# A change to a kernel

A Trainium2 kernel in Tile for eight cores. Each change is traced through the code before it is run; then its result is given, and at the end why.

## The inputs

From the reference program:

~~~python
kernel_name = 'mk_decoder_preln_d1_seqx_r8_586054'
~~~

The reference program's inputs, by name, type and shape, before any split over the cores:

~~~text
x: bfloat16 [1, 1024, 128]
ctx_1024: bfloat16 [1, 6404, 128]
L0_attn_W_dq: bfloat16 [128, 32]
L0_attn_W_uq: bfloat16 [32, 128]
L0_attn_W_dkv: bfloat16 [128, 32]
L0_attn_W_uk: bfloat16 [32, 128]
L0_attn_W_uv: bfloat16 [32, 128]
L0_attn_W_o: bfloat16 [128, 128]
L0_xattn_Wq: bfloat16 [128, 16, 8]
L0_xattn_Wk: bfloat16 [128, 16, 8]
L0_xattn_Wv: bfloat16 [128, 16, 8]
L0_xattn_Wo: bfloat16 [16, 8, 128]
L0_ffn_w_gate: bfloat16 [384, 128]
L0_ffn_w_up: bfloat16 [384, 128]
L0_ffn_w_down: bfloat16 [128, 384]
~~~

## The kernel

This version passes the check below. Parts that the changes do not touch are left out, as marked.

~~~python
import math
import ml_dtypes
import numpy as np
import concourse.bass as bass
from concourse import mybir
F32 = mybir.dt.float32
BF16 = mybir.dt.bfloat16
ALU = mybir.AluOpType
ACTF = mybir.ActivationFunctionType
AX = mybir.AxisListType
NEG = -1.0e30
MAGIC = 1.5 * 2.0**23
def input_shard_spec():
    return {}
def _const_tables():
    p = np.arange(128)
    ident = np.eye(128, dtype=np.float32)
    cent = np.eye(128, dtype=np.float32) - 1.0 / 128.0
    delta32 = np.zeros((128, 2, 4, 16), np.float32)
    e16 = np.zeros((128, 4, 16), np.float32)
    for r in range(128):
        delta32[r, (r % 32) // 16, :, r % 16] = 1.0
        if r % 32 < 16:
            e16[r, :, r % 32] = 1.0
    bd = np.zeros((128, 4), np.float32)
    bd[p, (p // 8) % 4] = 1.0
    ones_row = np.zeros((128, 128), np.float32)
    ones_row[::32, :] = 1.0
    vsel = np.zeros((128, 8), np.float32)
    for r in range(128):
        for g in range(8):
# ... lines 32 to 35 left out
    )
    core = np.zeros((8, 128, 384), np.float32)
    for c in range(8):
        i32 = (p % 32)[:, None]
# ... lines 40 to 45 left out
def kernel(tc, ins, outs):
    nc = tc.nc
    V, A, T, G = nc.vector, nc.scalar, nc.tensor, nc.gpsimd
# ... lines 49 to 57 left out
    PE_DVE = {mybir.EngineType.PE, mybir.EngineType.DVE}
    PAD = {mybir.EngineType.PE, mybir.EngineType.Activation, mybir.EngineType.DVE}
    groups = [list(range(8))]
    PC = 3 * 128 + 3 * 8 * 17
    def sync_after(inst, target):
        tc.add_manual_dep(
            inst.ins,
            target.ins.name,
            mybir.DependencyInfo(mybir.DependencyClass.Sync, mybir.DependencyReason.DATA),
            reason="pair the row tiles",
        )
    with contextlib.ExitStack() as es:
        cp = es.enter_context(tc.sbuf_pool(name="const", bufs=1))
        wp = es.enter_context(tc.sbuf_pool(name="work", bufs=1))
        pp = es.enter_context(tc.sbuf_pool(name="ptile", bufs=6))
        tp2 = es.enter_context(tc.sbuf_pool(name="ctile", bufs=1))
        sp = es.enter_context(tc.psum_pool(name="ps", bufs=3))
        mp = es.enter_context(tc.psum_pool(name="pm", bufs=1))
        A.preload_act_table_set("natural_log_exp_and_others")
        def ps2(dtype=F32, n=1024):
            return sp.tile([128, n], dtype, tag="S", name="S")
        def pm(dtype=F32, n=512):
            return mp.tile([128, n], dtype, tag="M", name="M")
        xr = x.rearrange("(j p) d -> p j d", p=128)
        xt = cp.tile([128, 8, 128], BF16, name="xt")
        nc.sync.dma_start(out=xt[:, 0:4, :], in_=xr[:, 0:4, :])
        xm = cp.tile([128, 128], BF16, name="xm")
        nc.sync.dma_start(
            out=xm[:].rearrange("p (a d) -> p a d", a=1),
            in_=x.rearrange("(i c) d -> i c d", c=8)[:, bass.ds(pid, 1), :],
        )
        tab = cp.tile([128, tab_np.shape[1]], BF16, name="tab")
        nc.scalar.dma_start(out=tab[:, 0:256], in_=tab_d[:, 0:256])
        wd = cp.tile([128, 64], BF16, name="wd")
        nc.scalar.dma_start(out=wd[:, 0:32], in_=ins["L0_attn_W_dq"][:, :])
        nc.scalar.dma_start(out=wd[:, 32:64], in_=ins["L0_attn_W_dkv"][:, :])
        wu = cp.tile([64, 3, 128], BF16, name="wu")
        for k, nm in enumerate(("L0_attn_W_uq", "L0_attn_W_uk", "L0_attn_W_uv")):
            G.dma_start(
                out=wu[:, k, :], in_=ins[nm][:, :].unsqueeze(0).broadcast_to([2, 32, 128])
            )
        ctx_o = cp.tile([128, 8, 128], BF16, name="ctx_o")
        nc.sync.dma_start(
            out=ctx_o[:, 0:6, :].rearrange("p (a c) d -> p a (c d)", a=1),
            in_=ctx[0:6144, :].rearrange("(r p c) d -> p r (c d)", r=8, p=128)[:, bass.ds(pid, 1), :],
        )
        wk = cp.tile([128, 128], BF16, name="wk")
        wv = cp.tile([128, 128], BF16, name="wv")
        nc.sync.dma_start(out=ctx_o[:, 6:8, :], in_=ctx[6144:6400, :].rearrange("(p c) d -> p c d", p=128))
        G.dma_start(out=wk[:], in_=ins["L0_xattn_Wk"].rearrange("d n h -> d (n h)"))
        G.dma_start(out=wv[:], in_=ins["L0_xattn_Wv"].rearrange("d n h -> d (n h)"))
        nc.sync.dma_start(out=xt[:, 4:8, :], in_=xr[:, 4:8, :])
        cm = cp.tile([128, 384], BF16, name="cm")
        nc.sync.dma_start(
            out=cm[:].rearrange("p (a k) -> p a k", a=1),
            in_=core_d[:].rearrange("c p k -> p c k")[:, bass.ds(pid, 1), :],
        )
        nc.sync.dma_start(out=tab[:, 256:], in_=tab_d[:, 256:])
        cf = cp.tile([128, f32_np.shape[1]], F32, name="cf")
        nc.sync.dma_start(out=cf[:], in_=f32_d[:])
        wq = cp.tile([128, 128], BF16, name="wq")
        wo_s = cp.tile([128, 128], BF16, name="wo_s")
        wo_x = cp.tile([128, 128], BF16, name="wo_x")
        ctx_l = cp.tile([4, 128], BF16, name="ctx_l")
        nc.sync.dma_start(out=ctx_l[:], in_=ctx[6400:6404, :])
        nc.sync.dma_start(out=wo_s[:], in_=ins["L0_attn_W_o"][:, :])
        nc.sync.dma_start(out=wq[:], in_=ins["L0_xattn_Wq"].rearrange("d n h -> d (n h)"))
        nc.sync.dma_start(out=wo_x[:], in_=ins["L0_xattn_Wo"].rearrange("n h d -> (n h) d"))
        wg = cp.tile([128, 3, 128], BF16, name="wg")
        nc.sync.dma_start(out=wg[:], in_=ins["L0_ffn_w_gate"].rearrange("(t p) d -> p t d", p=128))
        wup = cp.tile([128, 3, 128], BF16, name="wup")
        nc.sync.dma_start(out=wup[:], in_=ins["L0_ffn_w_up"].rearrange("(t p) d -> p t d", p=128))
        wdn = cp.tile([128, 384], BF16, name="wdn")
        nc.sync.dma_start(out=wdn[:], in_=ins["L0_ffn_w_down"][:, :])
        ident = tab[:, 0:128]
        cent = tab[:, 128:256]
        delta32 = tab[:, 256:384]
        e16 = tab[:, 384:448]
        ones_row = tab[:, 452:580]
        vsel = tab[:, 580:588]
        identf = cf[:, 0:128]
        neg32 = cm[:, 0:256]
        negt = cm[:, 256:384]
        oall = mp.tile([128, 512], F32, tag="O", name="oall")
        wuq4 = cp.tile([64, 4, 4, 4, 8], BF16, name="wuq4")
        L = cp.tile([128, 4, 128], BF16, name="L")
        aT_s = cp.tile([128, 128], BF16, name="aT_s")
        aT_x = cp.tile([128, 128], BF16, name="aT_x")
        wq4 = cp.tile([128, 4, 4, 4, 8], BF16, name="wq4")
        v_self = cp.tile([128, 8, 8, 32], BF16, name="v_self")
        kv_o = cp.tile([128, 2, PC], BF16, name="kv_o")
        kv_c = cp.tile([128, 2 * 128 + 2 * 8 * 17], BF16, name="kv_c")
        kv_all = [cp.tile([128, 8, PC], BF16, name=f"kv_all{k}") for k in range(2)]
        slots = [cp.tile([1, 8, k], F32, name=f"slot{n}") for n, k in enumerate((1, 2, 1, 1))]
        every = cp.tile([128, 8, 128], BF16, name="every")
        ones1 = cp.tile([1, 128], F32, name="ones1")
        inv1 = cp.tile([1, 128], F32, name="inv1")
        floors = cp.tile([1, 4], F32, name="floors")
        warm = cp.tile([128, 1], F32, name="warm")
        pars = [cp.tile([128, k], F32, name=f"par{n}") for n, k in enumerate((1, 2, 1, 1))]
        v_l = cp.tile([128, 8, 32], BF16, name="v_l")
        k_l = cp.tile([128, 32], BF16, name="k_l")
        cl = cp.tile([128, 4, 32], BF16, name="cl")
        qx = cp.tile([128, 2, 256], BF16, name="qx")
        qa = cp.tile([128, 512], BF16, name="qa")
        kmx = cp.tile([128, 6], BF16, name="kmx")
        kmb = cp.tile([128, 4], BF16, name="kmb")
        bnd = cp.tile([128, 2], F32, name="bnd")
        q_st = cp.tile([128, 256], BF16, name="q_st")
        m_st = cp.tile([128, 256], BF16, name="m_st")
        kv_st = cp.tile([128, 2, PC], BF16, name="kv_st")
        mxp = cp.tile([128, 4, 18], F32, name="mxp")
        mxx = cp.tile([128, 4], F32, name="mxx")
        unsafe = cp.tile([1, 1], mybir.dt.int32, name="unsafe")
        cc = es.enter_context(
            tc.collective(
                replica_groups=groups,
                shared_outs=[k[:] for k in kv_all] + [s[:] for s in slots] + [every[:]],
                sems=7,
            )
        )
        pad = es.enter_context(contextlib.ExitStack())
        pad.enter_context(tc.manual_schedule(engines=PAD))
        V.memset(wuq4[:], 0.0)
        V.memset(L[:], 0.0)
        V.memset(aT_s[:], 0.0)
        V.memset(aT_x[:], 0.0)
        V.memset(wq4[:], 0.0)
        V.memset(cl[:], 0.0)
        V.memset(v_l[:], 0.0)
        G.memset(kmb[:], 0.0)
        V.memset(oall[:], 0.0)
        kv_ov = kv_o[:, :, 384:].rearrange("p u (c g k) -> p u c g k", c=3, g=8)
        kv_cv = kv_c[:, 256:].rearrange("p (c g k) -> p c g k", c=2, g=8)
        G.memset(kv_o[:, :, 384:], 1.0)
        G.memset(kv_c[:, 256:], 1.0)
        G.memset(v_self[:], 0.0)
        G.memset(v_self[:, :, :, 16:17], 1.0)
        G.memset(ones1[:], 1.0)
        G.memset(inv1[:], 1.0 / 32767.0)
        G.memset(floors[:], 1e-12)
        G.memset(floors[:, 2:3], 65536.0e-12)
        G.memset(warm[:], 0.0)
        G.partition_all_reduce(warm[:], warm[:], 128, bass.bass_isa.ReduceOp.absmax)
        lnb = cp.tile([128, 2], F32, name="lnb")
        V.memset(lnb[:, 0:1], 1e-5)
        V.memset(lnb[:, 1:2], math.log(8.0**-0.5))
        def ln_stats(tiles, name, scaled=False):
            n = len(tiles)
            st = wp.tile([128, n, 6], F32, name=name + "_st")
            mv = wp.tile([128, n, 2], F32, name=name + "_mv")
            for k, t_ in enumerate(tiles):
                V.bn_stats(out=st[:, k, :], in_=t_)
            for k in range(n):
                V.bn_aggr(out=mv[:, k, :], in_=st[:, k, :])
            r = wp.tile([128, n], F32, name=name + "_r")
            l = wp.tile([128, n], F32, name=name + "_l")
            A.activation(out=l[:], in_=mv[:, :, 1], func=ACTF.Ln, bias=lnb[:, 0:1])
            m = n - 1 if scaled else n
            A.activation(out=r[:, 0:m], in_=l[:, 0:m], func=ACTF.Exp, scale=-0.5)
            if scaled:
                A.activation(out=r[:, m:n], in_=l[:, m:n], func=ACTF.Exp, scale=-0.5, bias=lnb[:, 1:2])
            return mv, r
        xT = wp.tile([128, 9, 128], BF16, name="xT")
        cs = wp.tile([128, 9, 32], F32, name="cs")
        cb = wp.tile([128, 9, 64], BF16, name="cb")
        cT = wp.tile([64, 9, 128], BF16, name="cT")
        kh = wp.tile([128, 1024], BF16, name="kh")
        kl = wp.tile([128, 1024], BF16, name="kl")
        qh = wp.tile([128, 512], BF16, name="qh")
        ql = wp.tile([128, 512], BF16, name="ql")
        wc = wp.tile([128, 2, 64], BF16, name="wc")
        SL = ((0, 5), (5, 9))
        SRC = (
            [xt[:, j, :] for j in range(4)] + [xm[:]],
            [xt[:, j, :] for j in range(4, 8)],
        )
        rst = {}
        def q_stats(half):
            rst[half] = ln_stats(SRC[half], f"ln1{half}", half == 0)[1]
        def q_xT(half):
            s0, s1 = SL[half]
            n = s1 - s0
            pt = ps2(BF16, 2048)
            for k in range(n):
                T.transpose(out=pt[:, 128 * k : 128 * k + 128], in_=SRC[half][k], identity=ident)
            A.copy(out=xT[:, s0:s1, :].rearrange("p j t -> p (j t)"), in_=pt[:, 0 : 128 * n])
        def q_c(half):
            s0, s1 = SL[half]
            pc = ps2()
            for k in range(s1 - s0):
                wsl = slice(0, 32) if s0 + k == 4 else slice(32, 64)
                o_ = pc[:, 32 * k : 32 * k + 32]
                T.matmul(out=o_, lhsT=xT[:, s0 + k, :], rhs=wc[:, 0, wsl], start=True, stop=False)
                T.matmul(out=o_, lhsT=xT[:, s0 + k, :], rhs=wc[:, 1, wsl], start=False, stop=True)
            return pc
        def q_cs(half, pc):
            s0, s1 = SL[half]
            n = s1 - s0
            V.tensor_tensor(
                out=cs[:, s0:s1, :],
                in0=pc[:, 0 : 32 * n].rearrange("p (j k) -> p j k", j=n),
                in1=rst[half][:].unsqueeze(2).broadcast_to([128, n, 32]),
                op=ALU.mult,
            )
            V.tensor_copy(out=cb[:, s0:s1, 0:32], in_=cs[:, s0:s1, :])
            V.tensor_tensor(
                out=cb[:, s0:s1, 32:64], in0=cs[:, s0:s1, :], in1=cb[:, s0:s1, 0:32], op=ALU.subtract
            )
        def q_cT(half):
            s0, s1 = SL[half]
            n = s1 - s0
            pt = ps2(BF16, 2048)
            for k in range(n):
                T.transpose(out=pt[0:64, 128 * k : 128 * k + 128], in_=cb[:, s0 + k, :], identity=ident)
            A.copy(out=cT[:, s0:s1, :].rearrange("p j t -> p (j t)"), in_=pt[0:64, 0 : 128 * n])
        def q_kq(half):
            t0 = 0 if half == 0 else 5
            pq = pm()
            for r in range(4):
                T.matmul(
                    out=pq[:, 0:256].rearrange("p (b r i) -> p r b i", b=4, r=4)[:, r, :, :],
                    lhsT=wuq4[:, r, :, :, :].rearrange("p a b c -> p (a b c)"),
                    rhs=cT[:, 4, 64 * half : 64 * half + 64].rearrange("p (b i) -> p b i", i=16),
                    start=True,
                    stop=True,
                )
            pk = ps2()
            T.matmul(
                out=pk[:, 0:512],
                lhsT=wu[:, 1, :],
                rhs=cT[:, t0 : t0 + 4, :].rearrange("p j t -> p (j t)"),
                start=True,
                stop=True,
            )
            return pq, pk
        def q_kq_copy(half, pq, pk):
            ks = slice(512 * half, 512 * half + 512)
            qs = slice(256 * half, 256 * half + 256)
            A.copy(out=kh[:, ks], in_=pk[:, 0:512])
            V.tensor_copy(out=qh[:, qs], in_=pq[:, 0:256])
            V.tensor_tensor(out=ql[:, qs], in0=pq[:, 0:256], in1=qh[:, qs], op=ALU.subtract)
            V.tensor_tensor(out=kl[:, ks], in0=pk[:, 0:512], in1=kh[:, ks], op=ALU.subtract)
        def q_v(half):
            t0 = 0 if half == 0 else 5
            pv = pm()
            for k in range(4):
                T.matmul(
                    out=pv[:, 128 * k : 128 * k + 128], lhsT=cT[:, t0 + k, :], rhs=wu[:, 2, :], start=True, stop=True
                )
            return pv
        def q_vcopy(half, pv, copy=A.copy):
            copy(
                out=v_self[:, 4 * half : 4 * half + 4, :, 0:16],
                in_=pv[:, 0:512].rearrange("p (j g k) -> p j g k", j=4, g=8),
            )
        mx = wp.tile([128, 2, 4, 4], F32, name="mx")
        mrow = wp.tile([128, 512], BF16, name="mrow")
        deferred = []
        def max_gen(a, u, hps=(0, 1)):
# ... lines 318 to 320 left out
            band = k0 + kn == nk
            pss = {hp: ps2() for hp in hps}
            hgs = [hg for hg in range(4) if hg // 2 in hps]
            qc = slice(128 * a, 128 * a + 128)
            def view(t):
                return t[:].rearrange("p (b k) -> p b k", b=2)[:, :, 0:kn]
            def reduce(hp, src=None):
                return V.tensor_reduce(
                    out=mx[:, u, a, 2 * hp : 2 * hp + 2], in_=view(src or pss[hp]), axis=AX.X, op=ALU.max
                )
            def evacuate(hp):
                t = wp.tile([128, 1024], F32, name=f"mxs{a}{u}{hp}")
                A.copy(out=view(t), in_=view(pss[hp]))
                deferred.append(lambda: reduce(hp, t))
            for step in range(4 if band else 3):
                for hg in hgs:
                    rows = slice(32 * hg, 32 * hg + 32)
                    c0 = 512 * (hg % 2)
                    ps = pss[hg // 2]
                    if step < 3:
                        T.matmul(
                            out=ps[:, c0 : c0 + kn],
                            lhsT=(qh, ql, qh)[step][rows, qc],
                            rhs=(kh, kh, kl)[step][rows, k0 : k0 + kn],
                            start=step == 0,
                            stop=step == 2 and not band,
                        )
                    else:
                        T.matmul(
                            out=ps[:, c0 + kn - 256 : c0 + kn],
                            lhsT=delta32[rows, :],
                            rhs=neg32[rows, :],
                            start=False,
                            stop=True,
                        )
                yield None
            yield reduce, evacuate
        def max_mm(a, u, hps=(0, 1)):
            for r in max_gen(a, u, hps):
                pass
            return r[0]
# ... lines 362 to 377 left out
        def sa_geom(half, jp):
            js = (2 * jp, 2 * jp + 1)
            c0 = [max(64 * j, 256 * half) for j in js]
            w = [256 * (half + 1) - c for c in c0]
            return js, c0, w, (0, w[0])
        def sa_s(half, jp, steps, pss=None, after=None):
            js, c0, w, off = sa_geom(half, jp)
            pss = pss or [ps2(), ps2()]
            for n, j in enumerate(js):
                diag = 64 * j >= 256 * half
                kc = slice(128 * j, 128 * j + 128)
                qc = slice(c0[n], c0[n] + w[n])
                for step in steps:
                    if step == 4 and not diag:
                        continue
                    for hg in range(4):
# ... lines 394 to 396 left out
                        if step < 4:
                            lhsT = (
                                kh[rows, kc] if step in (0, 2) else kl[rows, kc] if step == 1 else ones_row[rows, :]
                            )
                            rhs = (qh, qh, ql, mrow)[step][rows, qc]
                            mm = T.matmul(
# ... lines 403 to 406 left out
                                stop=step == 3 and not diag,
                                skip_group_check=True,
                            )
                        else:
                            mm = T.matmul(
                                out=ps[:, b0 : b0 + 64],
                                lhsT=negt[rows, :],
                                rhs=e16[rows, :],
                                start=False,
                                stop=True,
                                skip_group_check=True,
                            )
                        if after is not None:
# ... lines 420 to 422 left out
        def sa_e(half, jp, pss):
            _, _, w, _ = sa_geom(half, jp)
            pts, acts = [], []
            for hp in range(2):
                pt_ = pp.tile([128, 2, 512], BF16, tag="P", name="P")
# ... lines 428 to 433 left out
                )
                pts.append(pt_)
            return pts, acts
        UNITS = ((0,), (1,), (2,), (3,), (4,), (5,), (6, 7))
        def unit_geom(n):
            js = UNITS[n]
            c0 = [max(64 * j, 256) for j in js]
            w = [512 - c for c in c0]
            return js, c0, w, [sum(w[:k]) for k in range(len(js))]
        def unit_s(n):
            js, c0, w, off = unit_geom(n)
            ps = ps2()
            for hp in range(2):
                if hp == 1:
                    T.drain()
                for k, j in enumerate(js):
                    kc = slice(128 * j, 128 * j + 128)
                    qc = slice(c0[k], c0[k] + w[k])
                    diag = j >= 4
                    for step in range(5 if diag else 4):
                        for b in range(2):
                            hg = 2 * hp + b
                            rows = slice(32 * hg, 32 * hg + 32)
                            b0 = 512 * b + 256 * hp + off[k]
                            if step < 4:
                                T.matmul(
                                    out=ps[:, b0 : b0 + w[k]],
                                    lhsT=(kh[rows, kc], kl[rows, kc], kh[rows, kc], ones_row[rows, :])[step],
                                    rhs=(qh, qh, ql, mrow)[step][rows, qc],
                                    start=step == 0 and k == 0 and hp == 0,
                                    stop=step == 3 and not diag,
                                    skip_group_check=True,
                                )
                            else:
                                T.matmul(
                                    out=ps[:, b0 : b0 + 64],
                                    lhsT=negt[rows, :],
                                    rhs=e16[rows, :],
                                    start=False,
                                    stop=True,
                                    skip_group_check=True,
                                )
            return [ps]
        def unit_e(n, pss):
            _, _, w, _ = unit_geom(n)
            pt_ = pp.tile([128, 2, 512], BF16, tag="P", name="P")
            act = A.activation(
                out=pt_[:].rearrange("p b (h k) -> p b h k", h=2)[:, :, :, 0 : sum(w)],
                in_=pss[0][:].rearrange("p (b h k) -> p b h k", b=2, h=2)[:, :, :, 0 : sum(w)],
                func=ACTF.Exp,
            )
            return [pt_], [act]
        def unit_pv(n, pt_):
            js, c0, w, off = unit_geom(n)
            for k, j in enumerate(js):
                for g in range(8):
# ... lines 490 to 493 left out
                    T.matmul(
                        out=oall[32 * ct : 32 * ct + 32, o0 : o0 + w[k] // 2].rearrange("p (b k) -> p b k", k=32),
                        lhsT=v_self[:, j, g, :],
                        rhs=pt_[:, b, p0 : p0 + w[k]].rearrange("p (b k) -> p b k", k=64)[
                            :, :, 32 * e : 32 * e + 32
                        ],
                        start=False,
                        stop=False,
                        skip_group_check=True,
                    )
        def sa_pv(half, jp, pts, hp, start):
            js, c0, w, off = sa_geom(half, jp)
            for n, j in enumerate(js):
                for ct in range(4):
# ... lines 508 to 510 left out
                    T.matmul(
                        out=oall[32 * ct : 32 * ct + 32, o0 : o0 + w[n] // 2].rearrange("p (b k) -> p b k", k=32),
                        lhsT=v_self[:, j, g, :],
                        rhs=pts[hp][:, b, off[n] : off[n] + w[n]].rearrange("p (b k) -> p b k", k=64)[
                            :, :, 32 * e : 32 * e + 32
                        ],
                        start=(start and n == 0 and hp == 0),
                        stop=False,
                        skip_group_check=True,
                    )
        def attn_t(o_ap, aT, half, name, blocked, copy=None):
            copy = copy or V.tensor_copy
            osb = wp.tile([128, 256], F32, name=name + "_osb")
            if blocked:
                for h in range(2):
                    copy(
                        out=osb[:, 128 * h : 128 * h + 128].rearrange("p (r b i) -> p b r i", r=2, b=4),
                        in_=o_ap[:, 128 * h : 128 * h + 128].rearrange("p (b r i) -> p b r i", r=2, b=4),
                    )
            else:
                copy(out=osb[:], in_=o_ap)
            tp = pm()
            for k in range(4):
                T.transpose(out=tp[0:64, 128 * k : 128 * k + 128], in_=osb[:, 64 * k : 64 * k + 64], identity=identf)
            yield
            tv = tp[0:64, :].rearrange("q (h e c k) -> q h e c k", h=2, e=2, c=4)
            rden = wp.tile([64, 2, 2, 4], F32, name=name + "_rden")
            V.reciprocal(out=rden[:], in_=tv[:, :, :, :, 16])
            av = wp.tile([64, 2, 4, 2, 8], BF16, name=name + "_av")
            for e in range(2):
                V.tensor_tensor(
                    out=av[:, :, :, e, :],
                    in0=tv[:, :, e, :, 8 * e : 8 * e + 8],
                    in1=rden[:, :, e, :].unsqueeze(3).broadcast_to([64, 2, 4, 8]),
                    op=ALU.mult,
                )
            ta = pm(BF16, 1024)
            T.transpose(out=ta[:, 0:64], in_=av[:].rearrange("p a b c d -> p (a b c d)"), identity=ident[0:64, 0:64])
            yield
            copy(out=aT[:, bass.ds(half * 64, 64)], in_=ta[:, 0:64])
        def attn_out(aT, wo, resid, name, res):
            if name == "xa":
                with tc.If(flag[0] > 0):
                    cross_guarded()
            po = pm()
            T.matmul(out=po[:, 0:128], lhsT=aT[:], rhs=wo, start=True, stop=True)
            yield
            xo = wp.tile([128, 128], F32, name=name + "_x")
            V.tensor_tensor(out=xo[:], in0=po[:, 0:128], in1=resid, op=ALU.add)
            res.append(xo)
        def cross_q(x1, half):
            mv2, r2 = ln_stats([x1[:]], f"ln2{half}")
            yield
            xn2 = wp.tile([128, 128], BF16, name=f"xn2{half}")
# ... lines 565 to 570 left out
            xn2T = wp.tile([128, 64], BF16, name=f"xn2T{half}")
            (A.copy if half == 0 else V.tensor_copy)(out=xn2T[:], in_=ta[:, 64 * half : 64 * half + 64])
            pq = pm()
            for r in range(4):
# ... lines 575 to 582 left out
            if half == 0:
                A.activation(out=qx[:, half, :], in_=pq[:, 0:256], func=ACTF.Copy, scale=8.0**-0.5)
            else:
                V.tensor_scalar(
                    out=qx[:, half, :], in0=pq[:, 0:256], scalar1=8.0**-0.5, scalar2=None, op0=ALU.mult
                )
        x1s = []
        def sa_finish(half):
            yield from attn_t(oall[:, 0:256], aT_s, half, f"sa{half}", True, A.copy if half == 0 else None)
            yield from attn_out(aT_s, wo_s[:], xm[:], f"sa{half}", x1s)
            yield from cross_q(x1s[-1], half)
        ctx_t = tp2.tile([128, 1024], BF16, tag="ctxT", name="ctxT")
        def prep_t():
            t1 = pm(BF16, 1024)
            for k in range(8):
                T.transpose(out=t1[:, 128 * k : 128 * k + 128], in_=ctx_o[:, k, :], identity=ident)
            for k in range(2):
                A.copy(out=ctx_t[:, 512 * k : 512 * k + 512], in_=t1[:, 512 * k : 512 * k + 512])
        def prep_k(u, copy=A.copy):
            t2 = oall
            T.matmul(
                out=t2[:, 0:384], lhsT=wk[:], rhs=ctx_t[:, 384 * u : 384 * u + 384], start=True, stop=True
            )
            copy(out=kv_o[:, u, 0:384], in_=t2[:, 0:384])
        def prep_v(u, copy=A.copy):
            t3 = oall
            for k in range(3):
                c = 3 * u + k
# ... lines 611 to 621 left out
        def prep_send(u):
            inc = cc.remote_dma_broadcast_einops(
                kv_all[u][:], kv_o[:, u, :], remote_sem=cc.sems[u], repeat="R p f -> S p R f"
            )
            cc.wait_inc(cc.sems[u], inc, acquire=[kv_all[u][:]])
# ... lines 627 to 659 left out
        def k_of(c):
            if c < 2:
                return kv_c[:, 128 * c : 128 * c + 128]
            u, i = (c - 2) // 24, (c - 2) % 24
            return kv_all[u][:, i // 3, 128 * (i % 3) : 128 * (i % 3) + 128]
        def v_of(c, g):
            if c < 2:
                return kv_cv[:, c, g, :]
            u, i = (c - 2) // 24, (c - 2) % 24
            o = 384 + 136 * (i % 3) + 17 * g
            return kv_all[u][:, i // 3, o : o + 17]
        def cross_s(half, st, after):
            pss = [ps2(), ps2()]
            for n in range(2):
                kc = k_of(2 * st + n)
                for hg in range(4):
                    rows = slice(32 * hg, 32 * hg + 32)
                    b0 = 512 * (hg % 2) + 256 * n
                    mm = T.matmul(
                        out=pss[hg // 2][:, b0 : b0 + 256],
                        lhsT=kc[rows, :],
                        rhs=qx[rows, half, :],
                        start=True,
                        stop=True,
                    )
                    if after is not None:
                        sync_after(mm, after)
                        after = None
            return pss
        def cross_e(pss):
            pts, acts = [], []
            for hp in range(2):
                pt_ = pp.tile([128, 2, 512], BF16, tag="P", name="P")
                acts.append(
                    A.activation(out=pt_[:].rearrange("p a b -> p (a b)"), in_=pss[hp][:], func=ACTF.Exp)
                )
                pts.append(pt_)
            return pts, acts
        def cross_pv(base, st, pts, hp, start):
            for n in range(2):
                for ct in range(4):
                    g = 4 * hp + ct
                    b, e = ct // 2, ct % 2
                    T.matmul(
                        out=oall[32 * ct : 32 * ct + 17, base + 128 * hp : base + 128 * hp + 128],
                        lhsT=v_of(2 * st + n, g),
                        rhs=pts[hp][:, b, 256 * n + 128 * e : 256 * n + 128 * e + 128],
                        start=(start and hp == 0 and n == 0),
                        stop=False,
                        skip_group_check=True,
                    )
        def cross_last(half, base):
            ps = ps2()
            for hg in range(4):
                rows = slice(32 * hg, 32 * hg + 32)
                T.matmul(out=ps[rows, 0:256], lhsT=k_l[rows, :], rhs=qx[rows, half, :], start=True, stop=True)
            last_pv(ps, base)
        def last_pv(ps, base):
            pt_ = pp.tile([128, 2, 512], BF16, tag="P", name="P")
            A.activation(out=pt_[:, 0, 0:256], in_=ps[:, 0:256], func=ACTF.Exp)
            for g in range(8):
                ct, e = g % 4, g % 2
                T.matmul(
                    out=oall[32 * ct : 32 * ct + 32, base + 128 * (g // 4) : base + 128 * (g // 4) + 128],
                    lhsT=v_l[:, g, :],
                    rhs=pt_[:, 0, 128 * e : 128 * e + 128],
                    start=False,
                    stop=True,
                    skip_group_check=True,
                )
        LIMIT = 60.0
        flag = []
        def bound_k(n):
            if n < 4:
                src = kv_all[n // 2][:, 4 * (n % 2) : 4 * (n % 2) + 4, 0:384]
                V.tensor_reduce(out=kmx[:, n : n + 1], in_=src, axis=AX.XY, op=ALU.max, apply_absolute_value=True)
            else:
                for m, src in ((4, kv_c[:, 0:256]), (5, k_l[:])):
                    V.tensor_reduce(
                        out=kmx[:, m : m + 1], in_=src, axis=AX.X, op=ALU.max, apply_absolute_value=True
                    )
# ... lines 741 to 752 left out
            G.partition_all_reduce(bnd[:, 1:2], bnd[:, 0:1], 128, bass.bass_isa.ReduceOp.absmax)
            V.tensor_scalar(out=unsafe[:], in0=bnd[0:1, 1:2], scalar1=LIMIT, scalar2=None, op0=ALU.is_gt)
        def bound_load():
            flag.append(nc.values_load(unsafe[:], min_val=0, max_val=1))
        def cross_guarded():
            qf = qx[:].rearrange("p h q -> p (h q)")
            with tc.For_i(0, 4) as a:
                V.tensor_copy(out=q_st[:, 0:128], in_=qf[:, bass.ds(a * 128, 128)])
                def piece(k_rows, w, n):
                    for hp in range(2):
                        ps = ps2()
                        for e in range(2):
                            rows = slice(64 * hp + 32 * e, 64 * hp + 32 * e + 32)
                            T.matmul(
                                out=ps[:, 512 * e : 512 * e + w],
                                lhsT=q_st[rows, 0:128],
                                rhs=k_rows(rows),
                                start=True,
                                stop=True,
                            )
                        V.tensor_reduce(
                            out=mxp[:, 2 * hp : 2 * hp + 2, n],
                            in_=ps[:].rearrange("p (b k) -> p b k", b=2)[:, :, 0:w],
                            axis=AX.X,
                            op=ALU.max,
                        )
                piece(lambda rows: kv_c[rows, 0:256], 256, slice(0, 1))
                piece(lambda rows: k_l[rows, 0:4], 4, slice(1, 2))
                with tc.For_i(0, 8) as r:
                    for u in range(2):
                        V.tensor_copy(out=kv_st[:, u, :], in_=kv_all[u][:, bass.ds(r, 1), :])
                        piece(lambda rows: kv_st[rows, u, 0:384], 384, bass.ds(r + (2 + 8 * u), 1))
                V.tensor_reduce(out=mxx[:], in_=mxp[:], axis=AX.X, op=ALU.max)
                V.tensor_scalar(
                    out=L[:, 0, :].rearrange("p (h k) -> p h k", k=32)[:, :, 0],
                    in0=mxx[:],
                    scalar1=-1.0,
                    scalar2=None,
                    op0=ALU.mult,
                )
                pmr = pm()
                T.matmul(out=pmr[:, 0:128], lhsT=L[:, 0, :], rhs=ident, start=True, stop=True)
                V.tensor_copy(out=mrow[:, bass.ds(a * 128, 128)], in_=pmr[:, 0:128])
            with tc.For_i(0, 2) as half:
                V.tensor_copy(out=q_st[:], in_=qf[:, bass.ds(half * 256, 256)])
                V.tensor_copy(out=m_st[:], in_=mrow[:, bass.ds(half * 256, 256)])
                def chunk(k_rows, v_cols, start):
                    pss = [ps2(), ps2()]
                    for hg in range(4):
                        rows = slice(32 * hg, 32 * hg + 32)
                        o_ = pss[hg // 2][:, 512 * (hg % 2) : 512 * (hg % 2) + 256]
                        T.matmul(out=o_, lhsT=k_rows(rows), rhs=q_st[rows, :], start=True, stop=False)
                        T.matmul(out=o_, lhsT=ones_row[rows, :], rhs=m_st[rows, :], start=False, stop=True)
                    for hp in range(2):
                        pt_ = pp.tile([128, 2, 512], BF16, tag="P", name="P")
                        A.activation(
                            out=pt_[:, :, 0:256],
                            in_=pss[hp][:].rearrange("p (b k) -> p b k", b=2)[:, :, 0:256],
                            func=ACTF.Exp,
                        )
                        for ct in range(4):
                            T.matmul(
                                out=oall[32 * ct : 32 * ct + 17, 128 * hp : 128 * hp + 128],
                                lhsT=v_cols(4 * hp + ct),
                                rhs=pt_[:, ct // 2, 128 * (ct % 2) : 128 * (ct % 2) + 128],
                                start=start and hp == 0,
                                stop=False,
                                skip_group_check=True,
                            )
                for c in range(2):
                    chunk(lambda rows: k_of(c)[rows, :], lambda g: v_of(c, g), c == 0)
                with tc.For_i(0, 8) as r:
                    for u in range(2):
                        V.tensor_copy(out=kv_st[:, u, :], in_=kv_all[u][:, bass.ds(r, 1), :])
                        for k in range(3):
                            chunk(
                                lambda rows: kv_st[rows, u, 128 * k : 128 * k + 128],
                                lambda g: kv_st[:, u, 384 + 136 * k + 17 * g : 401 + 136 * k + 17 * g],
                                False,
                            )
                ps = ps2()
                for hg in range(4):
                    rows = slice(32 * hg, 32 * hg + 32)
                    T.matmul(out=ps[rows, 0:256], lhsT=k_l[rows, :], rhs=q_st[rows, :], start=True, stop=False)
                    T.matmul(
                        out=ps[rows, 0:256], lhsT=ones_row[rows, 0:32], rhs=m_st[rows, :], start=False, stop=True
                    )
                last_pv(ps, 0)
                for _ in attn_t(oall[:, 0:256], aT_x, half, "xg", False):
                    pass
        BASE = (256, 0)
        def pipeline(steps, bg, pss):
            def s_of(step, after):
                if step[0] == "x":
                    return cross_s(step[1], step[2], after)
                return unit_s(step[1])
            def e_of(step, pss):
                return cross_e(pss) if step[0] == "x" else unit_e(step[1], pss)
            def pv_of(step, pts, hp, first):
                if step[0] == "x":
                    cross_pv(BASE[step[1]], step[2], pts, hp, first)
                elif hp == 0:
                    unit_pv(step[1], pts[0])
            exps = []
            seen = set()
            prev = None
            for i, step in enumerate(steps):
                pts, acts = e_of(step, pss)
                exps += acts
                if i + 1 < len(steps):
                    pss = s_of(steps[i + 1], exps[-2])
                if prev is not None:
                    pv_of(prev[0], prev[1], 1, False)
                first = step[0] == "x" and step[1] not in seen
                if first:
                    seen.add(step[1])
                pv_of(step, pts, 0, first)
                prev = (step, pts)
                for fn in bg.get(i, ()):
                    fn()
            pv_of(prev[0], prev[1], 1, False)
        q_xT(0)
        pw = pm()
        T.matmul(out=pw[:, 0:64], lhsT=cent, rhs=wd[:], start=True, stop=True)
        q_stats(0)
        V.tensor_copy(out=wc[:, 0, :], in_=pw[:, 0:64])
        V.tensor_tensor(out=wc[:, 1, :], in0=pw[:, 0:64], in1=wc[:, 0, :], op=ALU.subtract)
        pc = q_c(0)
        q_cs(0, pc)
        q_cT(0)
        for r in range(4):
            V.tensor_copy(
                out=wuq4[:, r, :, r, :], in_=wu[:, 0, :].rearrange("p (g r d) -> p g r d", g=4, r=4)[:, :, r, :]
            )
        pq, pk = q_kq(0)
        q_stats(1)
        q_kq_copy(0, pq, pk)
        q_xT(1)
        red = max_mm(0, 0)
        pc = q_c(1)
        red(0)
        red(1)
        prep_t()
        red = max_mm(1, 0)
        prep_k(0)
        q_cs(1, pc)
        q_cT(1)
        red(0)
        red(1)
        pq, pk = q_kq(1)
        A.copy(out=kh[:, 512:1024], in_=pk[:, 0:512])
        V.tensor_copy(out=qh[:, 256:512], in_=pq[:, 0:256])
        V.tensor_tensor(out=ql[:, 256:512], in0=pq[:, 0:256], in1=qh[:, 256:512], op=ALU.subtract)
        prep_v(0)
        prep_send(0)
        max_row(0)
        V.tensor_tensor(out=kl[:, 512:1024], in0=pk[:, 0:512], in1=kh[:, 512:1024], op=ALU.subtract)
        for r in range(4):
            G.tensor_copy(
                out=wq4[:, r, :, r, :], in_=wq[:].rearrange("p (g r d) -> p g r d", g=4, r=4)[:, :, r, :]
            )
        ss0 = sa_s(0, 0, range(5))
        prep_k(1, V.tensor_copy)
        p0, _ = sa_e(0, 0, ss0)
        q_vcopy(0, q_v(0), V.tensor_copy)
        prep_v(1, V.tensor_copy)
        prep_send(1)
        ss1 = sa_s(0, 1, range(5))
        p1, _ = sa_e(0, 1, ss1)
        sa_pv(0, 0, p0, 0, True)
        sa_pv(0, 0, p0, 1, True)
        prep_c()
        m20 = max_gen(2, 0)
        next(m20)
        sa_pv(0, 1, p1, 0, False)
        sa_pv(0, 1, p1, 1, False)
        next(m20)
        fin = sa_finish(0)
        next(fin)
        next(m20)
        r20, e20 = next(m20)
        next(fin)
        next(fin)
        e20(0)
        m21 = max_gen(2, 1)
        for _ in range(4):
            next(m21)
        r21, e21 = next(m21)
        next(fin)
        r20(1)
        next(fin)
        next(fin)
        next(fin, None)
        r21(0)
        pss0 = cross_s(0, 0, None)
        r21(1)
        pad.close()
        last = prep_last()
        def dequant(w_ap, name):
            w4 = w_ap.rearrange("p (b k) -> p b k", k=32)
            s = wp.tile([128, 12], F32, name=name + "_s")
            V.tensor_reduce(out=s[:], in_=w4, axis=AX.X, op=ALU.max, apply_absolute_value=True)
            V.tensor_scalar(out=s[:], in0=s[:], scalar1=1.0 / 7.0, scalar2=1e-12, op0=ALU.mult, op1=ALU.max)
            si = wp.tile([128, 12], F32, name=name + "_si")
            V.reciprocal(out=si[:], in_=s[:])
            wn = wp.tile([128, 12, 32], F32, name=name + "_wn")
            V.tensor_tensor(out=wn[:], in0=w4, in1=si[:].unsqueeze(2).broadcast_to([128, 12, 32]), op=ALU.mult)
            V.tensor_scalar(out=wn[:], in0=wn[:], scalar1=MAGIC, scalar2=MAGIC, op0=ALU.add, op1=ALU.subtract)
            V.tensor_scalar(out=wn[:], in0=wn[:], scalar1=-8.0, scalar2=7.0, op0=ALU.max, op1=ALU.min)
            wb = wp.tile([128, 384], BF16, name=name + "_wb")
            V.tensor_tensor(
                out=wb[:].rearrange("p (b k) -> p b k", k=32),
                in0=wn[:],
                in1=s[:].unsqueeze(2).broadcast_to([128, 12, 32]),
                op=ALU.mult,
            )
            wT = cp.tile([128, 384], BF16, name=name + "_wT")
            tp = pm(BF16, 1024)
            for t in range(3):
                T.transpose(out=tp[:, 128 * t : 128 * t + 128], in_=wb[:, 128 * t : 128 * t + 128], identity=ident)
            V.tensor_copy(out=wT[:], in_=tp[:, 0:384])
            return wT
        def max_tail(u, hp):
            max_mm(3, u, (hp,))(hp)
        wts = {}
        def dq_bg(w_ap, name):
            wts[name] = dequant(w_ap, name)
        with tc.manual_schedule(engines=PE_DVE):
            steps = [("x", 0, k) for k in range(8)]
            xs = iter(range(8, 25))
            for n, gap in enumerate((2, 2, 2, 1, 1, 1, 0)):
                steps.append(("s", n))
                steps += [("x", 0, next(xs)) for _ in range(gap)]
            steps += [("x", 0, k) for k in xs]
            sa_end = steps.index(("s", 6))
            b0 = len(steps)
            steps += [("x", 1, k) for k in range(25)]
            fin1 = sa_finish(1)
            bg = {k: [] for k in range(len(steps))}
            bg[0] += [lambda: max_tail(0, 0)]
            bg[1] += [lambda: max_tail(0, 1)] + deferred
            bg[2] += [lambda: max_tail(1, 0)]
            bg[3] += [lambda: max_tail(1, 1)]
            bg[4] += [lambda: q_vcopy(1, q_v(1), V.tensor_copy)]
            bg[5] += [lambda: max_row(1)]
            bg[8] += [lambda: next(last, None)]
            bg[9] += [lambda: next(last, None)]
            bg[11] += [lambda: cross_last(0, 256)]
            bg[12] += [lambda: bound_k(0), lambda: bound_k(1)]
            bg[14] += [lambda: bound_k(2), lambda: bound_k(3), lambda: bound_k(4)]
            for k in range(sa_end + 1, b0):
                bg[k] += [lambda: next(fin1, None)]
            xa0 = attn_t(oall[:, 256:512], aT_x, 0, "xa0", False)
            for k in range(b0 + 1, b0 + 5):
                bg[k] += [lambda: next(xa0, None)]
            bg[b0 + 6] += [lambda: cross_last(1, 0)]
            bg[b0 + 7] += [bound_q]
            bg[b0 + 8] += [lambda: dq_bg(wg[:].rearrange("p t d -> p (t d)"), "wg")]
            bg[b0 + 10] += [lambda: dq_bg(wup[:].rearrange("p t d -> p (t d)"), "wu")]
            bg[b0 + 12] += [lambda: dq_bg(wdn[:], "wd")]
            bg[b0 + 14] += [bound_load]
            pipeline(steps, bg, pss0)
        x1 = x1s[-1]
        wgT, wuT, wdT = wts["wg"], wts["wu"], wts["wd"]
        for _ in attn_t(oall[:, 0:256], aT_x, 1, "xa1", False):
            pass
        x2s = []
        for _ in attn_out(aT_x, wo_x[:], x1[:], "xa", x2s):
            pass
        x2 = x2s[0]
        mv3, r3 = ln_stats([x2[:]], "ln3")
        xn3 = wp.tile([128, 128], F32, name="xn3")
        V.tensor_scalar(
            out=xn3[:], in0=x2[:], scalar1=mv3[:, 0, 0:1], scalar2=r3[:], op0=ALU.subtract, op1=ALU.mult
        )
        def global_scale(n, stats, k, lhsT=inv1):
            G.partition_all_reduce(pars[n][:], stats[:], 128, bass.bass_isa.ReduceOp.absmax)
            inc = cc.remote_dma_broadcast_einops(
                slots[n][:], pars[n][0:1, :], remote_sem=cc.sems[2 + n], repeat="R p f -> S p R f"
            )
            cc.wait_inc(cc.sems[2 + n], inc, acquire=[slots[n][:]])
            bp = pm()
            T.matmul(
# ... lines 1036 to 1048 left out
            sc = wp.tile([128, k], F32, name=f"sc{n}")
# ... lines 1050 to 1052 left out
            si = wp.tile([128, k], F32, name=f"si{n}")
            V.reciprocal(out=si[:], in_=sc[:])
            return sc, si
        def absmax(out_ap, in_ap):
            V.tensor_reduce(out=out_ap, in_=in_ap, axis=AX.X, op=ALU.max, apply_absolute_value=True)
        def quant(out_ap, in_ap, sc):
            V.tensor_scalar(out=out_ap, in0=in_ap, scalar1=sc, scalar2=MAGIC, op0=ALU.mult, op1=ALU.add)
            V.tensor_scalar(
                out=out_ap, in0=out_ap, scalar1=MAGIC + 32767.0, scalar2=MAGIC - 32768.0, op0=ALU.min, op1=ALU.max
            )
        def scaled(out_ap, in_ap, sc):
            V.tensor_scalar(out=out_ap, in0=in_ap, scalar1=MAGIC, scalar2=sc, op0=ALU.subtract, op1=ALU.mult)
        def ft(name, n=384, k=F32):
            return wp.tile([128, n], k, name=name)
        pad.enter_context(tc.manual_schedule(engines={mybir.EngineType.DVE}))
        st0, st1, st2, st3 = (ft(f"st{n}", k) for n, k in enumerate((1, 2, 1, 1)))
        absmax(st0[:], xn3[:])
        tA = ps2()
        T.transpose(out=tA[:, 0:128], in_=xn3[:], identity=identf)
        s0, i0 = global_scale(0, st0, 1)
# ... lines 1073 to 1075 left out
        scaled(xqT[:], tq[:, 0:128], s0[:, 0:1])
        pg = ps2()
        for u, w in enumerate((wgT, wuT)):
            for t in range(3):
# ... lines 1080 to 1111 left out
        l3 = wp.tile([1, 128], F32, name="l3")
# ... lines 1113 to 1121 left out
        V.tensor_scalar(out=oq[:], in0=tq[:], scalar1=MAGIC, scalar2=None, op0=ALU.subtract)
        pd = ps2()
        for t in range(3):
            T.matmul(
# ... lines 1126 to 1140 left out
~~~

## The check

Each version is built for the chip and then run in the instruction-level simulator with its race detector on. The run must end, and the outputs must be finite and agree with the reference within bounds. A version can fail by a data race, a semaphore race, a deadlock, NaN or inf, wrong values, a read of memory that it has not written, or a refusal by the build. The simulator fills memory that was never written with NaN and refuses most reads of bytes that still belong to an earlier tile. Tile gives a tile its slot at its first write; tiles of one tag take their slots in the order in which the code first writes them, while other ready work may be reordered; a deadlock over slots is found when the kernel is built.

## Change 1, to the kernel above

~~~diff
--- before.py
+++ after.py
@@ -153,6 +153,7 @@
         ones1 = cp.tile([1, 128], F32, name="ones1")
         inv1 = cp.tile([1, 128], F32, name="inv1")
         floors = cp.tile([1, 4], F32, name="floors")
+        zeros = cp.tile([128, 128], BF16, name="zeros")
         warm = cp.tile([128, 1], F32, name="warm")
         pars = [cp.tile([128, k], F32, name=f"par{n}") for n, k in enumerate((1, 2, 1, 1))]
         v_l = cp.tile([128, 8, 32], BF16, name="v_l")
@@ -198,6 +199,7 @@
         G.memset(floors[:], 1e-12)
         G.memset(floors[:, 2:3], 65536.0e-12)
         G.memset(warm[:], 0.0)
+        G.memset(zeros[:], 0.0)
         G.partition_all_reduce(warm[:], warm[:], 128, bass.bass_isa.ReduceOp.absmax)
         lnb = cp.tile([128, 2], F32, name="lnb")
         V.memset(lnb[:, 0:1], 1e-5)
@@ -840,6 +842,14 @@
                 last_pv(ps, 0)
                 for _ in attn_t(oall[:, 0:256], aT_x, half, "xg", False):
                     pass
+        def busy(o_, rhs, n):
+            for _ in range(n):
+                T.matmul(
+                    out=o_, lhsT=zeros[:], rhs=rhs[:, 0, 0:256], start=False, stop=False, skip_group_check=True
+                )
+        def fill(o_, n):
+            for _ in range(n):
+                T.matmul(out=o_[:, 0:256], lhsT=zeros[:], rhs=kh[:, 0:256], start=True, stop=True)
         BASE = (256, 0)
         def pipeline(steps, bg, pss):
             def s_of(step, after):
@@ -867,6 +877,7 @@
                 if first:
                     seen.add(step[1])
                 pv_of(step, pts, 0, first)
+                busy(oall[:, BASE[step[1]] : BASE[step[1]] + 256] if step[0] == "x" else oall[:, 0:256], pts[0], 4)
                 prev = (step, pts)
                 for fn in bg.get(i, ()):
                     fn()
@@ -940,8 +951,12 @@
         r21, e21 = next(m21)
         next(fin)
         r20(1)
+        junk = ps2()
+        fill(junk, 4)
         next(fin)
+        fill(junk, 2)
         next(fin)
+        fill(junk, 3)
         next(fin, None)
         r21(0)
         pss0 = cross_s(0, 0, None)
~~~

### Trace

1. The diff, hunk by hunk.
   - `zeros`: a new [128,128] BF16 SBUF tile in pool `const`, 256 bytes per partition.
   - `G.memset(zeros[:], 0.0)`: GpSimd writes all of it.
   - `busy` and `fill`: TensorE matmuls with `zeros` as stationary operand. `busy` reads `rhs[:, 0, 0:256]` and accumulates; `fill` reads `kh[:, 0:256]` and writes `o_[:, 0:256]`.
   - In `pipeline`, four `busy` matmuls per step, reading `pts[0]` (tag P) and writing 256 columns of `oall` (tag O).
   - Before the pipeline: `junk = ps2()` (tag S, 3 slots) and 4 + 2 + 3 fills among the `next(fin)` calls.

2. `zeros`. The 256 bytes are small growth, and part of the tile sizes is left out, so no sum is formed. The writer is `G.memset(zeros[:], 0.0)` into SBUF, which GpSimd may write. It covers all 128 columns and all partitions before the first `fill`. Tile orders the GpSimd write before the TensorE read. Closed.

3. `fill` operands. `lhsT` is [128,128] BF16 and `rhs` is [128,256] BF16, both in SBUF. The output is 256 fp32 columns, 1 KiB inside one 2 KiB bank. `kh[:, 0:256]` is written by `A.copy(out=kh[:, ks], ...)` with `ks` = 0:512 in `q_kq_copy(0, ...)`, long before. Each fill is its own `start=True, stop=True` group. Legal and defined.

4. Slots of tag S. Does `junk` exhaust the three slots? Each tile is [128,1024] F32, 4 KiB, two banks. `m20` takes two. `m21` takes the third and then the one that `e20(0)` evacuated. After that, m20's hp 1, m21's hp 0 and m21's hp 1 are live. `r20(1)` stands just before `junk` and reads m20's hp 1 for the last time, so `junk` takes that slot at its first fill. DVE runs `r20(1)` in program order and it needs nothing from the fills.
   The last three fills come before `r21(0)` and `cross_s(0, 0, None)`. So `junk` can be released, and `r21(0)` releases m21's hp 0. The two tiles of `cross_s` have two slots, while m21's hp 1 waits for `r21(1)`. The count closes as long as the left-out lines of `cross_q` first-write no S tile between the fills. The printed `pq = pm()` there is tag M; the origin of `ta` is left out and is not guessed at.

5. Does `junk` followed by `cross_s` give a bank conflict on TensorE? The fills use all 128 rows; `cross_s` uses 32-row tiles. The Trainium skill's PSUM page warns of two different row tiles writing one bank × quadrant at once. A full-array matmul occupies every row group, so a following 32-row matmul shares a row group with it; these are not two disjoint row tiles side by side. The tensor-engine page also states that matmuls start and complete in program order. No conflict is shown.

6. `busy` on `oall`: does it damage the sums? The flag is `start=False`, and the product is 0 times whatever `pts[0]` holds.
   At step 0, ("x",0,0), `cross_pv` for hp 0 starts in columns 256:384 and clears the bank's bits in each quadrant. The `busy` output is `oall[:, 256:512]`. Columns 256:384 have their bits set and receive +0. Columns 384:512 have clear bits and are overwritten with 0, their bits becoming set. The later hp 1 pass adds onto 0, which equals the overwrite it did before.
   Partitions 17 to 31 of a quadrant only receive +0 on finite contents, since `V.memset(oall[:], 0.0)` covers the bank. At the first step of half 1 the base is 0; columns 128:256 become 0 in the same way. The half-0 result in 256:512 is not touched by `busy` there. The self sums in 0:256 were copied out by `fin1`, whose steps lie between `sa_end + 1` and `b0`. Values close, provided every rhs element is finite and written.

7. `busy` reads of `pts[0]`, ("x", ...) steps. `cross_e` writes `pt_[:].rearrange("p a b -> p (a b)")`, all 1024 columns. The read `rhs[:, 0, 0:256]` lies inside. Closed for steps 0 to 7 and every other x step.

8. The same read for ("s", n) steps. `unit_e` writes only `pt_[:].rearrange("p b (h k) -> p b h k", h=2)[:, :, :, 0 : sum(w)]`. With h=2, k runs to 256, so in b = 0 the h = 0 part is columns 0:256, the very columns that `busy` reads. What is `sum(w)`?
   - n = 0 to 3: `c0 = max(64*j, 256)` = 256, `w` = 256. All of 0:256 is written.
   - n = 4: j = 4, c0 = 256, w = 256. Written.
   - n = 5: j = 5, c0 = 320, w = 192. Only 0:192 is written.
   - n = 6: j = 6 and 7, c0 = 384 and 448, w = 128 and 64, sum 192. Only 0:192 is written.
   So at ("s", 5), `busy(... pts[0], 4)` reads columns 192:256 that this tile's writer skipped. Is there another writer? `unit_e` allocates a fresh `pp.tile(..., tag="P")` and makes a single activation; nothing else writes `pt_`. The existing reader `unit_pv` slices with a width `w[k]`, so it does not show those columns to be filled.

9. Whose bytes are they? Tag P has 6 slots. The steps list is x0–x7, then s0 at index 8, s1 at 11, s2 at 14, s3 at 17, s4 at 19, s5 at 21. By index 21 the 4 tiles of `sa_e` and two tiles for each x step have gone through the six slots many times. The slot of the s5 tile was therefore written before, by an earlier P tile. Columns 192:256 of b = 0 still belong to that earlier tile, and the simulator refuses such a read. The zero stationary operand does not help, because the refusal concerns the bytes read and not the product.

10. The remaining point, P slot lifetime: `busy` is issued right after `pv_of(step, pts, 0, first)`, and hp 1 of x steps still follows one step later, so no tile's life is extended past its existing last use for x steps. For s steps it extends by four matmuls. Nothing blocks.

11. Weighing. The `junk` slot and the `oall` flags close on the printed lines, apart from the left-out part of `cross_q`. The read of 64 unwritten columns of the s5 tile is met on every schedule, at step 21 of the pipeline, and again at s6. The forecast is a refused read of another tile's leftover bytes.

Verdict before the run: it reads memory that it has not written, or goes out of bounds (chance of passing: 4 in 100).

### Result

The version read memory that it had not written, or went out of bounds.

~~~text
concourse.bass_interp.WorkerFailure: Worker process crashed during simulation: 2 (exit code 1), 5 (exit code 1), 6 (exit code 1), 7 (exit code 1), 8 (exit code 1)
Worker 2 raised RuntimeError: Attempt to read data for sbuf tensor P_1450 (id: 135) accessed memory that's potentially conflicting with
- P_1310 (line 481, id: 129)
(The other workers' errors are in this exception's `raised`, and on stderr.)
~~~

## Trying a fix

Steps 8 and 9 found it: `busy` reads columns 0:256 of a P tile where `unit_e` wrote 0:192, at s5 and s6. The message's P_1450 is likely one of these tiles, and P_1310 the slot's earlier owner. A repair must read only written columns; both halves have 0:128 written at every step.

~~~diff
--- before.py
+++ after.py
@@ -846,5 +846,10 @@
             for _ in range(n):
                 T.matmul(
-                    out=o_, lhsT=zeros[:], rhs=rhs[:, 0, 0:256], start=False, stop=False, skip_group_check=True
+                    out=o_.rearrange("p (b k) -> p b k", b=2),
+                    lhsT=zeros[:],
+                    rhs=rhs[:, :, 0:128],
+                    start=False,
+                    stop=False,
+                    skip_group_check=True,
                 )
         def fill(o_, n):
~~~

The smallest `sum(w)` is 192, so columns 0:128 of b = 0 and b = 1 are written in every s tile, and x tiles are written whole. The matmul still streams 256 columns into the same 256 columns of `oall`. The view of two runs of 128 matches the operand's shape. The build already accepted the slots. What remains is a second fault hidden behind the refused read, in the bits of `oall` or in a non-finite operand; both appear closed on the printed lines. Chance of passing: 90 in 100.

The patched version passed the check.

The pass confirms that the refused read was the fault and that nothing behind it fails in the simulator; the patched version was not run on a chip. The patch cures the read: `rhs[:, :, 0:128]` lies inside what `unit_e` and `cross_e` write. It gives up nothing: four matmuls of 256 columns per step, `pts[0]` and the target in `oall` all stay. `fill` reads written columns of `kh` and needs no mending.

## Why change 1 failed

The rule comes from the message and the stated check: most reads of bytes that still belong to an earlier tile are refused. `unit_e` also stands in the passing kernel, with the same short write. There the printed `unit_pv` slice is `w[k]` wide, though its `p0` is left out, and that kernel passes.

On a chip the stale columns would likely be old Exp outputs, multiplied by a zero stationary operand. If they are finite the sums gain only zero, so by the code only the checker objects.

The trace in hindsight. The forecast was right. Step 8 decided it, by setting `sum(w)` = 192 against the 256 columns read; step 9 added the six slots. Both hold.

Step 10 gives one false reason, on which the verdict does not turn: the hp 1 pass reads `pts[1]`, since `cross_pv` takes `pts[hp]`, so in x steps too `busy` extends the life of `pts[0]` by four matmuls. The recount agrees with steps 8 and 9: s5 stands at index 21 and s6 at 23, both counted from 0, and n = 0 to 4 fill 256 columns. Before s5's tile there are 4 P tiles from `sa_e`, 32 from x steps, 5 from s steps and 1 from `cross_last`, so every slot had an owner.

Step 6 also says too much of partitions 17 to 31, that they only receive +0: by its own account columns 384:512 have clear bits at step 0, and there they are overwritten with 0, which is as harmless.

The patched version keeps `junk` and the zero adds to `oall` and passes, so in the simulator the doubts of steps 4 and 6 are settled. Step 4 rested partly on left-out lines of `cross_q`.

To carry over. When an added instruction reads a pool tile with a fixed width, compare that width with the narrowest write over all units that produce the tile. A zero operand does not excuse a read of bytes the tile never wrote.
